# A change to a kernel

A Trainium2 kernel in raw Bass. Each change is traced through the code before it is run; then its result is given, and at the end why.

## The inputs

The reference program's inputs, by name, type and shape:

~~~text
x: float32 [8, 256, 1024]
ctx_4096: float32 [8, 256, 1024]
pos_BxS2: int32 [8, 256]
mask_BxSxS2_ik0: int32 [8, 256, 256]
L0_xattn_Wq: float32 [1024, 4096]
L0_xattn_Wk: float32 [1024, 1024]
L0_xattn_Wv: float32 [1024, 1024]
L0_xattn_Wo: float32 [4096, 1024]
L0_ffn_qweight: int32 [128, 1024]
L0_ffn_qzeros: int32 [8, 128]
L0_ffn_scales: float32 [8, 1024]
L0_ffn_bias: float32 [1024]
~~~

## The kernel

This version passes the check below. Parts that the changes do not touch are left out, as marked.

~~~python
from contextlib import ExitStack
import numpy as np
import concourse.bass as bass
from concourse import mybir
ALU = mybir.AluOpType
ACT = mybir.ActivationFunctionType
F32 = mybir.dt.float32
F32R = mybir.dt.float32r
I32 = mybir.dt.int32
U8 = mybir.dt.uint8
AX = mybir.AxisListType
P = 128
E = 1024
KT = E // P
B, S = 8, 256
H, KVH, D = 32, 8, 128
HD2 = D // 2
HALVES = 2
HB = B // HALVES
HT = HB * S
TT = HT // P
CT = 512
NW = 512
# ... lines 24 to 31 left out
BITS = 4
NIB = 32 // BITS
GS = 128
L_M1, L_M7, L_M5, L_M2, L_M6, A11, A22 = range(7)
M1, M7, M4, M5, M3, M2, M6 = range(7)
BK_S, BK_Q, BK_T, BK_O = (0, 4), 2, 4, 6
# ... lines 38 to 43 stand in the diff
    steps = np.arange(0, D, 2, dtype=np.float32) / np.float32(D)
    inv_freq = np.float32(1) / np.power(THETA, steps.astype(np.float64)).astype(np.float32)
    freqs = np.arange(MAX_POS, dtype=np.float32)[:, None] * inv_freq[None]
# ... lines 47 to 49 left out
def build(nc, x, ctx_t, x_tiles, x_pieces, pos, mask, wq, wk, wv, wo, qweight, qzeros, scales, bias, table, ident, out):
    x_rows = x.rearrange("b s e -> (b s) e").rearrange("(r p) e -> r p e", p=P)
    o_rows = out.rearrange("b s e -> (b s) e").rearrange("(r p) e -> r p e", p=P)
    mask_rows = mask.rearrange("(h b) (q p) k -> h p b q k", p=P, b=HB)
    with ExitStack() as stack:
        def sem(name):
            return stack.enter_context(nc.semaphore(name))
        def dram(name, shape):
            return nc.dram_tensor(name, shape, F32, kind="Internal").ap()
        def sb(name, shape, dt):
            return stack.enter_context(nc.sbuf_tensor(name, shape, dt))
        identity = sb("identity", [P, P], F32)
        xring = [sb(f"xring{i}", [P, E], F32) for i in range(2)]
        wraw = [sb(f"wraw{i}", [P, E], F32) for i in range(2)]
        idx = sb("idx", [P, 2 * TT], I32)
        idx_neg = sb("idx_neg", [P, 2 * TT], I32)
        stats = sb("stats", [P, 2 * TT, 2, 6], F32)
        mean_var = sb("mean_var", [P, 2 * TT, 2], F32)
        ln_tmp = sb("ln_tmp", [P, 4, 2 * TT], F32)
        inv_std = sb("inv_std", [P, 2 * TT], F32)
# ... lines 70 to 72 left out
        ps = stack.enter_context(nc.psum_tensor("ps", [P, 8, NW], F32))
        with ExitStack() as early:
            def sb_ab(name, shape, dt):
                return early.enter_context(nc.sbuf_tensor(name, shape, dt))
# ... lines 77 to 81 left out
            scores = sb_ab("scores", [P, HB * 2 * NW], F32)
            probs = sb_ab("probs", [P, 2, 2, 2, S], F32)
            rope_tmp = sb_ab("rope_tmp", [P, 2, NW], F32)
# ... lines 85 to 88 left out
            ahead = [sb_ab(f"ahead{i}", [P, E], F32) for i in range(2)]
        with ExitStack() as late:
            def sb_c(name, shape, dt):
# ... lines 92 to 103 stand in the diff
        xc_dram = dram("xc_scratch", [8, P, 2, CT])
# ... lines 105 to 110 stand in the diff
        probs_t = [q_t[:, 4096 + i * 2048:6144 + i * 2048].rearrange("p (l a k n) -> p l a k n", l=2, a=4, k=2)
                   for i in range(2)]
# ... lines 113 to 115 left out
        score_v = scores[:, 0:2 * E].rearrange("p (r j n) -> p r j n", r=2, j=2)
        squares = [scores[:, i * E:(i + 1) * E] for i in range(2)]
        mask_add = scores[:, 2 * E:4 * E].rearrange("p (b n) -> p b n", b=HB)
        cring = [scores[:, i * E:(i + 1) * E].rearrange("p (k c) -> p k c", k=KT) for i in range(2)]
        cring_wv = [scores[:, i * E:(i + 1) * E].rearrange("p (a c) -> p a c", a=2) for i in range(2)]
# ... lines 121 to 124 left out
        x_tile = [b.rearrange("p (k t) -> p k t", k=KT) for b in xbuf]
        next_raw = [b[:, :].rearrange("p (k t) -> p k t", k=2) for b in (*xring, *ahead)]
# ... lines 127 to 129 left out
        rope_half = [rope_tmp, s_buf[:, 0:2 * NW].rearrange("p (a n) -> p a n", a=2)]
        moments = [probs[:, :, :, :, :].rearrange("p a b c k -> p (a b c k)").rearrange("p (i t) -> p i t", i=2),
                   scores[:, 2 * E:4 * E].rearrange("p (i t) -> p i t", i=2)]
        moment_rows = o_buf[0:2 * TT, 0, 0, :, :].rearrange("t a k -> t (a k)").rearrange("t (i p) -> t i p", p=P)[:, 0:2, :]
        rope_q = o_buf[:, :, :, :, :].rearrange("p a b c k -> p a (b c k)").rearrange("p c (w t) -> p c w t", w=2)
# ... lines 135 to 144 stand in the diff
        x_in = [sem(f"x_in{i}") for i in range(4)]
        raw_in = [sem(f"raw_in{i}") for i in range(2)]
# ... lines 147 to 150 left out
        right_in = [sem(f"right_in{i}") for i in range(2)]
# ... lines 152 to 154 left out
        dense_in, bias_in = sem("dense_in"), sem("bias_in")
# ... lines 156 to 160 left out
        out_stored = sem("out_stored")
# ... lines 162 to 167 left out
        ln_chain, ln_var, ln_root, ln_ready = sem("ln_chain"), sem("ln_var"), sem("ln_root"), sem("ln_ready")
# ... lines 169 to 177 left out
        av_done, o_copied, comb_done = sem("av_done"), sem("o_copied"), sem("comb_done")
        left_hi, left_lo = sem("left_hi"), sem("left_lo")
# ... lines 180 to 189 stand in the diff
                lh, ll = left(k)
                rh, rl = right(k)
                eng.matmul(dst, lh, rh, start=(k == first), stop=False)
                eng.matmul(dst, lh, rl, start=False, stop=False)
                mm = eng.matmul(dst, ll, rh, start=False, stop=(k == last))
            return mm
        def hold(eng):
            eng.sem_inc(held, 1)
# ... lines 198 to 203 left out
        def row_tile(r):
            tset, half, bb, qt = r // 8, r // 4 % 2, r // 2 % 2, r % 2
            return (half * HB + bb * 2 + tset) * 2 + qt
        M_LEFT = (L_M1, L_M7, A22, L_M5, A11, L_M2, L_M6)
        RIGHT_SUMS = {M1: ALU.add, M7: ALU.add, M4: ALU.subtract, M3: ALU.subtract, M6: ALU.add}
        EVEN, ODD = 0, 8
        M_TO = {M1: ((ODD, 1, ALU.add),),
                M7: ((EVEN, 0, ALU.add),),
                M4: ((EVEN, 0, ALU.add), (ODD, 0, ALU.add)),
                M5: ((EVEN, 0, ALU.subtract), (EVEN, 1, ALU.add)),
                M3: ((EVEN, 1, ALU.add), (ODD, 1, ALU.add)),
                M2: ((ODD, 0, ALU.add), (ODD, 1, ALU.subtract)),
                M6: ((ODD, 1, ALU.add),)}
        def spared(m):
            return len(M_TO[m]) == 2, sum(len(M_TO[i]) == 2 for i in range(m))
        def rights_in(s):
            n = s // 2 + 1
            return (n + min(n, PAIRS // 2)) * 16
        def sums_before(s):
# ... lines 223 to 229 stand in the diff
            def load_ring(item):
                if item >= 2:
# ... lines 232 to 234 left out
                elif item >= C_WV0:
# ... lines 236 to 239 left out
            def load_head(i, src):
                if i >= 2:
                    sp.wait_ge(w_lo, i - 1)
                sp.dma_start(w_raw[i % 2], src).then_inc(raw_in[i % 2], 16)
            def load_rows(t):
                if t >= 2:
                    sp.wait_ge(ln_chain, 2 * t - 2)
                sp.dma_start(xring[t % 2][:, :], x_rows[t]).then_inc(x_in[t % 2], 16)
            def load_piece(i):
                if i < 2:
                    sp.wait_ge(ln_chain, 4 * TT)
# ... lines 251 to 378 left out
            def attention(G, half, first=False, last=False, switch=False):
                g, nh = (0, 1) if switch else (G - half * 8 + 1, half)
                for u8 in range(UPG):
# ... lines 382 to 391 left out
                    if 0 <= j < 2 and not last:
                        src = wq[(2 * (p + 2) + j) % H] if switch else wq[G * 4 + (2 * par + 4 + j - 32 * half)]
# ... lines 394 to 439 left out
            def load_right(s):
# ... lines 441 to 452 left out
                elif m == M4:
                    sp.dma_start(blocks, wo[p, :, :, 0:NW].rearrange("j d c -> d j c")).then_inc(right_in[s % 2], 16)
                elif m == M3:
                    sp.dma_start(blocks, wo[p, :, :, NW:E].rearrange("j d c -> d j c")).then_inc(right_in[s % 2], 16)
                elif m == M5:
                    sp.dma_start(raw[:, 0:NW], wo[p, 1, :, NW:E]).then_inc(right_in[s % 2], 16)
                else:
                    sp.dma_start(raw[:, 0:NW], wo[p, 0, :, 0:NW]).then_inc(right_in[s % 2], 16)
# ... lines 461 to 467 left out
            for s in range(4, STEPS):
# ... lines 469 to 475 left out
                if s < 20:
                    r = (s - 4 + 8) % 16
                    sp.dma_start(rows[:, r, :], x_rows[row_tile(r)]).then_inc(rows_in[r // 8], 16)
                if s == 20:
                    sp.dma_start(packed, qweight).then_inc(dense_in, 16)
                if s == 21:
# ... lines 482 to 503 stand in the diff
            def kv_bank(k):
                if k >= 4:
# ... lines 506 to 509 left out
                return ps[:, BK_KV[k % 4], :]
            def value_unit(k, items=None, first=False):
                t = k % TT
                bank = kv_bank(k)
                for i in range(KT):
# ... lines 515 to 518 left out
                    mm = products(pe, bank, lambda i: [act_v[:, l, i, t * P:(t + 1) * P] for l in range(2)],
                                  lambda i: [wv_parts[:, i, l, :] for l in range(2)], [i], 0, KT - 1)
                mm.then_inc(kv_done, 1)
            def key_unit(k, head):
# ... lines 523 to 525 left out
                products(pe, kv_bank(k), lambda i: [wq_t[:, head % 2, i, l, :] for l in range(2)],
                         lambda i: [act_v[:, l, i, c * CT:(c + 1) * CT] for l in range(2)],
                         range(KT), 0, KT - 1).then_inc(kv_done, 1)
            def table_fill(f):
# ... lines 530 to 534 left out
                for i in range(4):
                    mm = pe.transpose(ps[:, BK_T + f % 2, i * P:(i + 1) * P],
# ... lines 537 to 560 left out
            def query(pair, i, part, m, pieces=None):
# ... lines 562 to 566 left out
                for k0 in (4 * part, 4 * part + 2):
                    if pieces is not None:
                        pe.wait_ge(next_lo, pieces + k0 // 2 + 1)
                    mm = products(pe, ps[:, BK_Q + j, :], lambda k: [wq_t[:, j, k, l, :] for l in range(2)],
# ... lines 571 to 574 left out
            def score(G, u8, first=False, fresh=False):
# ... lines 576 to 585 left out
                for j in range(2):
                    for qt in range(2):
                        q0 = b % 2 * S + qt * P
                        mm = products(pe, ps[:, BK_S[u8 % 2] + j, qt * S:(qt + 1) * S],
# ... lines 590 to 606 left out
            def turn(u8):
# ... lines 608 to 613 left out
                for kt in range(2):
                    bank = ps[:, tail_bank(u8) + kt, :].rearrange("p (a n i) -> p n a i", a=4, n=4)
                    for j in range(2):
                        for qt in range(2):
                            mm = pe.transpose(bank[:, 2 * j + qt], probs[:, par, j, qt, kt * P:(kt + 1) * P], identity[:, :])
# ... lines 619 to 661 left out
            def block_step(m, p, s, slot):
                pe.wait_ge(left_lo, s + 1)
                pe.wait_ge(right_lo, s + 1)
                ends = isinstance(p, int) and p == PAIRS - 1
                begins = isinstance(p, int) and p == 0
                onto = m == M7
                for i in range(8):
                    if begins:
                        if m > 0:
                            pe.wait_ge(m_out, 8 * (m - 1) + i + 1)
# ... lines 672 to 677 left out
                    lh, ll = [a_parts[:, slot, l, i * P:(i + 1) * P] for l in range(2)]
                    rh, rl = [b_parts[:, slot, l, :] for l in range(2)]
                    dst = ps[:, i, :]
                    pe.matmul(dst, lh, rh, start=(begins and not onto), stop=False, skip_group_check=True)
                    pe.matmul(dst, lh, rl, start=False, stop=False, skip_group_check=True)
                    mm = pe.matmul(dst, ll, rh, start=False, stop=ends, skip_group_check=True)
                    if i == 7:
                        mm.then_inc(step_done, 1)
                    elif ends:
                        mm.then_inc(m_done, 1)
            for m in range(7):
                block_step(m, 0, m * PAIRS, 0)
                with pe.Fori(0, 7) as h:
# ... lines 691 to 726 stand in the diff
                act.wait_ge(c_in[item % 2], (item // 2 + 1) * 16)
                if C_WV1 <= item < C_H1 or item >= C_WV0:
                    a = item - (C_WV1 if item < C_H1 else C_WV0)
                    act.wait_ge(kv_done, V_H0_N0 + TT if item < C_H1 else V_H1_N1 + TT)
                    act.activation(wv_parts[:, 2 * a:2 * a + 2, 0, :], cring_wv[item % 2], ACT.Copy).then_inc(c_hi, 1)
# ... lines 732 to 735 left out
                act.activation(act_v[:, 0, :, t * P:(t + 1) * P], cring[item % 2], ACT.Copy).then_inc(c_hi, 1)
            def head_hi(i, count, freed=None):
# ... lines 738 to 740 left out
                act.activation(wq_t[:, i % 2, :, 0, :], w_raw[i % 2], ACT.Copy).then_inc(w_hi, 1)
            def value_hi(k):
# ... lines 743 to 745 left out
                act.activation(kv_out[k % 4][:, 0, :], ps[:, BK_KV[k % 4], :], ACT.Copy).then_inc(kv_hi, 1)
            def store_unit(k):
                act.wait_ge(kv_lo, k + 1)
                src = kv_out[k % 4].bitcast(F32)
                if is_value(k):
                    t = k % TT
                    n = 1 if V_H0_N1 <= k < K_H1 else 0
                    b, kt = (HB if k >= V_H1_N1 else 0) + t // 2, t % 2
                    dst = v_dram[b, :, kt, :, n * NW:(n + 1) * NW]
                else:
                    half, u = (0, k - K_H0) if k < V_H0_N1 else (1, k - K_H1)
                    dst = k_dram[u // 2, half * 2 + u % 2]
# ... lines 758 to 854 left out
            def tail_high(u8):
                act.wait_ge(tail_turned, u8 - 3)
                act.wait_ge(av_done, TAIL + (u8 - 5))
                for kt in range(2):
                    bank = (BK_Q if u8 < 7 else BK_S[1]) + kt
# ... lines 860 to 922 left out
                attention(G)
            attention(7, switch=True)
# ... lines 925 to 940 stand in the diff
                    else:
                        act.wait_ge(step_done, (m + 1) * PAIRS)
                    act.activation(spare[:, i, :], ps[:, i, :], ACT.Copy).then_inc(m_spared, 1)
            for s in range(2, STEPS):
                step_hi(s)
                if s % PAIRS == 0:
# ... lines 947 to 971 stand in the diff
            def ring_lo(item):
                dve.wait_ge(c_hi, item + 1)
                if C_WV1 <= item < C_H1 or item >= C_WV0:
                    a = item - (C_WV1 if item < C_H1 else C_WV0)
                    dst, hi, src = (wv_parts[:, 2 * a:2 * a + 2, 1, :], wv_parts[:, 2 * a:2 * a + 2, 0, :],
                                    cring_wv[item % 2])
                else:
                    t = item % TT if item < TT else item - C_H1
                    dst, hi, src = (act_v[:, 1, :, t * P:(t + 1) * P], act_v[:, 0, :, t * P:(t + 1) * P],
                                    cring[item % 2])
                dve.tensor_tensor(dst, src, hi.bitcast(F32), ALU.subtract).then_inc(c_lo, 1)
            def head_lo(i):
                dve.wait_ge(w_hi, i + 1)
                dve.tensor_tensor(wq_t[:, i % 2, :, 1, :], w_raw[i % 2], wq_t[:, i % 2, :, 0, :].bitcast(F32),
                                  ALU.subtract).then_inc(w_lo, 1)
            def value_lo(k):
                dve.wait_ge(kv_hi, k + 1)
                dve.tensor_tensor(kv_out[k % 4][:, 1, :], ps[:, BK_KV[k % 4], :], kv_out[k % 4][:, 0, :].bitcast(F32),
                                  ALU.subtract).then_inc(kv_lo, 1)
            def rotate(tmp, bank, c, done):
                dve.tensor_tensor(tmp[:, 0, :], ps[:, bank, :], rope[:, c, 0, :], ALU.mult)
                dve.tensor_tensor(tmp[0:HD2, 1, :], ps[HD2:D, bank, :], rope[HD2:D, c, 1, :], ALU.mult)
                dve.tensor_tensor(tmp[HD2:D, 1, :], ps[0:HD2, bank, :], rope[0:HD2, c, 1, :],
                                  ALU.mult).then_inc(done, 1)
# ... lines 996 to 1138 left out
            def step_lo(s):
                dve.wait_ge(left_hi, s + 1)
                dve.tensor_tensor(a_parts[:, s % 2, 1, :], xring[s % 2][:, :], a_parts[:, s % 2, 0, :].bitcast(F32),
                                   ALU.subtract).then_inc(left_lo, 1)
# ... lines 1143 to 1160 left out
            def tail_low(u8):
                for kt in range(2):
                    dve.wait_ge(tail_hi, 2 * (u8 - 4) + kt + 1)
                    bank = (BK_Q if u8 < 7 else BK_S[1]) + kt
                    hi, lo = [probs_t[u8 % 2][:, l, :, kt, :] for l in range(2)]
# ... lines 1166 to 1234 left out
            def product_out(m):
                two, before = spared(m)
                for i in range(8):
                    if two:
                        dve.wait_ge(m_spared, 8 * before + i + 1)
                    elif i < 7:
                        dve.wait_ge(m_done, 7 * m + i + 1)
                    else:
                        dve.wait_ge(step_done, (m + 1) * PAIRS)
                    base, n, op = M_TO[m][0]
                    dst = rows[:, base + i, n * NW:(n + 1) * NW]
                    if op == ALU.add:
                        dve.tensor_tensor(dst, ps[:, i, :], dst, ALU.add).then_inc(m_out, 1)
                    else:
                        dve.tensor_tensor(dst, dst, ps[:, i, :], ALU.subtract).then_inc(m_out, 1)
            def product_again(m, i):
                base, n, op = M_TO[m][1]
# ... lines 1252 to 1277 stand in the diff
                    if m == M1:
                        dve.wait_ge(rows_in[1], 8 * 16)
                    if m == M7:
                        dve.wait_ge(rows_in[0], 8 * 16)
                    product_out(m)
                step_lo(s)
                if s > PAIRS and 2 <= s % PAIRS < 6:
                    if spared(s // PAIRS - 1)[0]:
                        for i in range(2):
                            product_again(s // PAIRS - 1, 2 * (s % PAIRS - 2) + i)
# ... lines 1288 to 1333 stand in the diff
                for t in range(TT):
                    i = half * TT + t
                    pool.indirect_dma_start(gathered[:, t, :], None, table,
                                            bass.IndirectOffsetOnAxis(ap=idx[:, i:i + 1], axis=0)).then_inc(table_in, 16)
            def rope_sum(tmp, wait, value, done):
                pool.wait_ge(wait, value)
                pool.tensor_tensor(tmp[:, 0, :], tmp[:, 0, :], tmp[:, 1, :], ALU.add).then_inc(done, 1)
# ... lines 1341 to 1352 left out
            def centre_piece(i):
# ... lines 1354 to 1356 left out
                pool.tensor_tensor(x_pair[i % 4], x_pair[i % 4], mean, ALU.subtract).then_inc(x_centred, 1)
            def centre_tile(t):
                pool.wait_ge(x_in[t % 4], (10 if t % 4 < 2 else 2) * 16 + (t // 4 + 1) * 16)
                mean = moments[0][:, 0, t * P:(t + 1) * P].rearrange("p (a t) -> p a t", a=1).broadcast_to([P, KT, P])
                pool.tensor_tensor(x_tile[t % 4], x_tile[t % 4], mean, ALU.subtract).then_inc(x_centred, 1)
# ... lines 1362 to 1382 left out
            def turned_lo(G, u8):
                pool.wait_ge(pt_hi, G * UPG + (u8 + 1))
                hi, lo = [probs_t[u8 % 2][:, l, :, :, :].rearrange("p a k n -> p (a k n)") for l in range(2)]
# ... lines 1386 to 1398 left out
            def step_lo(s):
                pool.wait_ge(right_hi, s + 1)
                pool.tensor_tensor(b_parts[:, s % 2, 1, :], wraw[s % 2][:, 0:NW], b_parts[:, s % 2, 0, :].bitcast(F32),
                                  ALU.subtract).then_inc(right_lo, 1)
            def right_summed(s):
# ... lines 1404 to 1407 left out
                one, two = wraw[s % 2][:, 0:NW], wraw[s % 2][:, NW:E]
                if m == M4:
                    one, two = two, one
                pool.tensor_tensor(wraw[s % 2][:, 0:NW], one, two, RIGHT_SUMS[m]).then_inc(right_sum, 1)
            def attention(G, first=False, last=False):
                for u8 in range(UPG):
# ... lines 1414 to 1427 left out
                    if last and u8 in (5, 6):
                        step_lo(u8 - 5)
# ... lines 1430 to 1434 left out
                attention(G)
            attention(7)
# ... lines 1437 to 1442 stand in the diff
                if s + 1 < STEPS:
                    right_summed(s + 1)
# ... lines 1445 to 1454 stand in the diff
    x = np.asarray(inputs["x"])
    tiles = x.reshape(HALVES * TT, P, KT, P)[:TT].transpose(0, 3, 2, 1)
    pieces = x.reshape(HALVES, 2, CT, KT // 2, 2, P)[1].transpose(0, 2, 4, 3, 1).reshape(KT, P, 2, CT)
    laid = {**inputs, "x_tiles": tiles, "x_pieces": pieces}
    a = {name: np.asarray(laid[name]) for name in _INS}
    a["ctx_4096"] = a["ctx_4096"].reshape(HALVES * TT, P, KT, P).transpose(0, 3, 2, 1)
    a["pos_BxS2"] = a["pos_BxS2"].reshape(HALVES * TT, P).T
    a["L0_xattn_Wq"] = a["L0_xattn_Wq"].reshape(KT, P, H, D).transpose(2, 1, 0, 3)
    a["L0_xattn_Wk"] = a["L0_xattn_Wk"].reshape(KT, P, KVH, D).transpose(2, 1, 0, 3)
# ... lines 1464 to 1479 left out
~~~

## The check

Each version is built for the chip and then run in the instruction-level simulator with its race detector on. The run must end, and the outputs must be finite and agree with the reference within bounds. A version can fail by a data race, a semaphore race, a deadlock, NaN or inf, wrong values, a read of memory that it has not written, or a refusal by the build. The simulator fills memory that was never written with NaN and refuses most reads of bytes that still belong to an earlier tile. The race detector takes semaphore waits and drains, with what follows from them, as order. Queue order serves between TensorE's matmuls and transposes, except in the row-tile case below; on another engine it does not order a compute instruction's write after an earlier compute instruction's read, whatever the distance. It also counts as data races, when nothing orders them, two engines on one PSUM bank and 32-partition quadrant, reads included; two matmuls from different row tiles of one tiling mode into one bank and quadrant; and two Pool instructions in which different Q7 cores both read or both write the same 16 partitions, the cores being counted from each operand's start partition. A wait on an engine's compute instruction covers its earlier compute instructions. Most reads of SBUF or PSUM bytes last written under another tensor's name are refused, padding included.

## Change 1, to the kernel above

~~~diff
--- before.py
+++ after.py
@@ -38,6 +38,9 @@
 BK_KV = (6, 7, 0, 1)
 UNITS_A = 64
 V_H0_N0, K_H0, V_H0_N1, V_H1_N1, K_H1, V_H1_N0 = 0, 8, 24, 32, 40, 56
+D_M1, D_M2, D_M6, D_M7, D_M4, D_M5, D_M3 = range(7)
+D_RIGHT = (4, 5, 1, 2, 3, 0, 6)
+KS = KT // 2
 TILES = ((0, 0), (1, 0), (0, 1), (1, 1))
 C_H0, C_WV1, C_H1, C_WV0 = 0, 8, 12, 20
 def rope_table():
@@ -92,12 +95,14 @@
                 return late.enter_context(nc.sbuf_tensor(name, shape, dt))
             a_parts = sb_c("a_parts", [P, 2, 2, E], F32R)
             b_parts = sb_c("b_parts", [P, 2, 2, NW], F32R)
-            dense = sb_c("dense", [P, 4, E], F32)
+            left_c = sb_c("left_c", [P, KS, E], F32)
             rows = sb_c("rows", [P, 16, E], F32)
-            w_parts = sb_c("w_parts", [P, KT, 2, E], F32R)
-            zero_words = sb_c("zero_words", [P, E // NIB], I32)
+            turned = sb_c("turned", [P, 8 * E], F32)
+            left_b = sb_c("left_b", [P, KS, E], F32)
+            left_m = sb_c("left_m", [P, 2, E], F32)
             bias_rows = sb_c("bias_rows", [P, E], F32)
             spare = sb_c("spare", [P, 8, NW], F32)
+            xn = sb_c("xn", [P, 4, E], F32)
         k_dram = dram("k_scratch", [KVH, B // 2, P, 2, CT])
         v_dram = dram("v_scratch", [B, P, 2, 2, KVH * D])
         mean_dram = dram("mean_scratch", [2, HALVES * HT])
@@ -105,6 +110,8 @@
         rope_dram = dram("rope_scratch", [HALVES, 2, P, 2, CT])
         left_dram = dram("left_scratch", [7, HALVES * PAIRS, P, 2, S])
         sq_dram = dram("sq_scratch", [4, P, 4, S])
+        y_dram = dram("y_scratch", [2, KT, P, E])
+        w_dram = dram("w_scratch", [KS, P, 7, NW])
         act_v = act_t[:, :].rearrange("p (l k t) -> p l k t", l=2, k=KT)
         wv_parts = q_t[:, :].rearrange("p (k l c) -> p k l c", k=KT, l=2)
         q_parts = q_t[:, 0:4096].rearrange("p (c j l t) -> p c j l t", c=2, j=2, l=2)
@@ -135,10 +142,14 @@
         s_sums = s_buf[:, :].rearrange("p (o t) -> p o t", o=5)
         w_raw = [b[:, :].rearrange("p (k d) -> p k d", k=KT) for b in wraw]
         mask_i = o_buf[:, :, :, :, :].bitcast(I32).rearrange("p a b c k -> p a b c k")
-        packed, scale_rows = dense[:, 0, :].bitcast(I32), dense[:, 1, :]
-        zeros_f, w_full = dense[:, 2, :].bitcast(I32), dense[:, 3, :]
-        xn = [dense[:, i, :] for i in range(4)]
-        x2t = [a_parts[:, i, :, :].rearrange("p l (k t) -> p l k t", k=KT) for i in range(2)]
+        packed, scale_rows = turned[:, 0:E].bitcast(I32), turned[:, E:2 * E]
+        zeros_f = turned[:, 2 * E:3 * E].bitcast(I32)
+        w_pair = turned[:, 3 * E:5 * E].rearrange("p (h c) -> p h c", h=2)
+        w_sums = turned[:, 5 * E:7 * E].rearrange("p (o c) -> p o c", o=4)
+        zero_words = turned[:, 7 * E:7 * E + E // NIB].bitcast(I32)
+        turned_v = turned[:, :].rearrange("p (b k r i) -> p r k b i", b=4, k=KT, r=8)
+        turned_s = turned[:, :].rearrange("p (b k n) -> p k b n", b=4, k=KT)
+        main = [left_m[:, 0, :], left_m[:, 1, :], xring[0][:, :], xring[1][:, :]]
         ident_in, pos_in, mask_in = sem("ident_in"), sem("pos_in"), sem("mask_in")
         c_in = [sem(f"c_in{i}") for i in range(2)]
         wv_in = [sem(f"wv_in{i}") for i in range(4)]
@@ -180,10 +191,15 @@
         right_sum, right_hi, right_lo = sem("right_sum"), sem("right_hi"), sem("right_lo")
         step_done, m_done, m_out = sem("step_done"), sem("m_done"), sem("m_out")
         m_spared, m_added = sem("m_spared"), sem("m_added")
-        z_step, dq_step, wf_full, wf_hi, wf_lo = sem("z_step"), sem("dq_step"), sem("wf_full"), sem("wf_hi"), sem("wf_lo")
-        y_norm, y_done, y_hi, y_lo = sem("y_norm"), sem("y_done"), sem("y_hi"), sem("y_lo")
+        c_ld, b_ld, m_ld = [[sem(f"{n}_ld{k}") for k in range(KS)] for n in "cbm"]
+        w_made, w_summed, w_stored = sem("w_made"), sem("w_summed"), sem("w_stored")
+        y_norm, y_pool, y_turned, even_stored = sem("y_norm"), sem("y_pool"), sem("y_turned"), sem("even_stored")
+        odd_stored = [sem(f"odd_stored{k}") for k in range(KS)]
+        s1_made, left_summed, c_less = sem("s1_made"), sem("left_summed"), sem("c_less")
+        d_copied, d_out, u_added, biased, biased_v = (sem("d_copied"), sem("d_out"), sem("u_added"), sem("biased"),
+                                                      sem("biased_v"))
+        z_step, dq_step = sem("z_step"), sem("dq_step")
         held = sem("held")
-        ffn_done, ffn_added, biased = sem("ffn_done"), sem("ffn_added"), sem("biased")
         block = stack.enter_context(nc.Block())
         def products(eng, dst, left, right, ks, first, last):
             for k in ks:
@@ -223,7 +239,25 @@
             m, p = s // PAIRS, s % PAIRS
             return sum(PAIRS for i in range(m) if i in RIGHT_SUMS) + (p if m in RIGHT_SUMS else 0)
         STEPS = 7 * PAIRS
-        DENSE_AT = (25, 28, 34, 37, 40, 43, 54, 57)
+        DENSE_AT = (25, 27, 35, 37, 43, 45, 54, 56)
+        SUMS_AT = (28, 38, 46, 57)
+        EVEN_AT = (91, 92, 93, 94, 95, 102, 103, 104)
+        BIAS_AT = (93, 94, 95, 96, 101, 104, 107, 110)
+        END = STEPS + 7 * KS
+        def dense_part(s):
+            return (s - STEPS) // KS, (s - STEPS) % KS
+        def dense_left(d, k):
+            if d == D_M1:
+                return left_c[:, k, :]
+            return left_b[:, k, :] if d == D_M5 else main[k]
+        def bank_ready(eng, d, i):
+            if i < 7:
+                eng.wait_ge(m_done, 7 * (7 + d) + i + 1)
+            else:
+                eng.wait_ge(step_done, STEPS + (d + 1) * KS)
+        def store_turned(eng, tset, kt, a, done):
+            eng.dma_start(y_dram[tset, kt].rearrange("(b i) (a n) -> a i b n", b=4, a=4)[a],
+                          turned_s[32 * a:32 * a + 32, kt]).then_inc(done, 16)
         @block.sync
         def _(sp):
             sp.dma_start(identity[:, :], ident).then_inc(ident_in, 16)
@@ -482,22 +516,76 @@
                     sp.dma_start(scale_rows, scales.rearrange("r (a n) -> r a n", a=1).broadcast_to([KT, P // KT, E])
                                  ).then_inc(dense_in, 16)
                 if s == 22:
-                    sp.dma_start(zero_words[:, :],
+                    sp.dma_start(zero_words,
                                  qzeros.rearrange("g (a w) -> g a w", a=1).broadcast_to([KT, P // KT, E // NIB])
                                  ).then_inc(dense_in, 16)
                 if s == 23:
                     sp.dma_start(bias_rows[:, :], bias.rearrange("(a n) -> a n", a=1).broadcast_to([P, E])
                                  ).then_inc(bias_in, 16)
-            for r in range(16):
-                if r < 15:
-                    sp.wait_ge(ffn_added, 2 * r + 2)
-                    sp.dma_start(o_rows[row_tile(r)], rows[:, r, :]).then_inc(out_stored, 16)
-                else:
-                    for n in range(2):
-                        sp.wait_ge(ffn_added, 2 * r + n + 1)
-                        sp.dma_start(o_rows[row_tile(r)][:, n * NW:(n + 1) * NW], rows[:, r, n * NW:(n + 1) * NW]
-                                     ).then_inc(out_stored, 16)
-            sp.wait_ge(out_stored, 17 * 16)
+                if s - 5 in SUMS_AT:
+                    k = SUMS_AT.index(s - 5)
+                    sp.wait_ge(w_summed, 4 * k + 4)
+                    sp.dma_start(w_dram[k, :, 0:4, :], w_sums).then_inc(w_stored, 16)
+                    sp.dma_start(w_dram[k, :, 4, :], w_pair[:, 0, 0:NW]).then_inc(w_stored, 16)
+                    sp.dma_start(w_dram[k, :, 5:7, :], w_pair[:, 1, :].rearrange("p (o c) -> p o c", o=2)
+                                 ).then_inc(w_stored, 16)
+                if 107 <= s < 111:
+                    sp.wait_ge(y_turned, 8)
+                    for kt in (2 * (s - 107), 2 * (s - 107) + 1):
+                        for a in range(4):
+                            store_turned(sp, 0, kt, a, even_stored)
+            def dense_right(s):
+                d, k = dense_part(s)
+                sp.wait_ge(right_lo, s - 1)
+                sp.dma_start(wraw[s % 2][:, 0:NW], w_dram[k, :, D_RIGHT[d], :]).then_inc(right_in[s % 2], 16)
+            def dense_main(s, tset, kt, free):
+                sp.wait_ge(left_lo, free)
+                sp.dma_start(main[s % KS], y_dram[tset, kt]).then_inc(m_ld[s % KS], 16)
+            def store_half(r, n):
+                sp.dma_start(o_rows[row_tile(r)][:, n * NW:(n + 1) * NW], rows[:, r, n * NW:(n + 1) * NW]
+                             ).then_inc(out_stored, 16)
+            sp.wait_ge(even_stored, 32 * 16)
+            sp.wait_ge(w_stored, 12 * 16)
+            for s in range(STEPS, END):
+                d, k = dense_part(s)
+                if d == D_M1:
+                    sp.dma_start(left_c[:, k, :], y_dram[0, k]).then_inc(c_ld[k], 16)
+                elif d == D_M2:
+                    dense_main(s, 0, KS + k, s - 3)
+                elif d == D_M6:
+                    if k == 0:
+                        dense_right(s)
+                        sp.wait_ge(y_turned, 16)
+                        for j in range(2):
+                            for kt in (j, KS + j):
+                                for a in range(4):
+                                    store_turned(sp, 1, kt, a, odd_stored[j])
+                    sp.wait_ge(odd_stored[k], 8 * 16)
+                    dense_main(s, 1, k, s - 3)
+                    sp.dma_start(left_b[:, k, :], y_dram[1, KS + k]).then_inc(b_ld[k], 16)
+                elif d == D_M7:
+                    dense_main(s, 1, k, s - 3)
+                elif d == D_M4:
+                    dense_main(s, 1, KS + k, s - 3)
+                elif d == D_M3:
+                    dense_main(s, 0, KS + k, s - 7)
+                if s != STEPS + D_M6 * KS:
+                    dense_right(s)
+                if d == D_M4:
+                    for i in (2 * k, 2 * k + 1):
+                        sp.wait_ge(d_out, i + 1)
+                        store_half(i, 0)
+                if d == D_M3:
+                    for i in (2 * k, 2 * k + 1):
+                        sp.wait_ge(d_out, 24 + i + 1)
+                        store_half(8 + i, 0)
+            for i in range(8):
+                sp.wait_ge(d_out, 32 + i + 1)
+                store_half(8 + i, 1)
+            for i in range(8):
+                sp.wait_ge(d_out, 40 + i + 1)
+                store_half(i, 1)
+            sp.wait_ge(out_stored, 32 * 16)
         @block.tensor
         def _(pe):
             pe.wait_ge(ident_in, 16)
@@ -691,36 +779,31 @@
                     block_step(m, None, h * 2 + (m * PAIRS + 1), 1)
                     block_step(m, None, h * 2 + (m * PAIRS + 2), 0)
                 block_step(m, PAIRS - 1, m * PAIRS + PAIRS - 1, 1)
-            def y_fill(f):
-                r = f // 2
-                pe.wait_ge(y_norm, r + 1)
-                if f < 2:
-                    pe.wait_ge(m_out, 48 + f + 1)
-                else:
-                    pe.wait_ge(y_lo, f - 1)
-                for i in range(4):
-                    k = 4 * (f % 2) + i
-                    mm = pe.transpose(ps[:, f % 2, i * P:(i + 1) * P], xn[r % 4][:, k * P:(k + 1) * P], identity[:, :])
-                mm.then_inc(y_done, 1)
-            def dense(r):
-                pe.wait_ge(y_lo, 2 * r + 2)
-                for n in range(2):
-                    bank = 2 + 2 * (r % 2) + n
-                    if r < 2:
-                        pe.wait_ge(m_out, 48 + bank + 1)
-                    else:
-                        pe.wait_ge(ffn_added, 2 * (r - 2) + n + 1)
-                    products(pe, ps[:, bank, :], lambda k: [x2t[r % 2][:, l, k, :] for l in range(2)],
-                             lambda k: [w_parts[:, k, l, n * NW:(n + 1) * NW] for l in range(2)],
-                             range(KT), 0, KT - 1).then_inc(ffn_done, 1)
-            pe.wait_ge(wf_lo, KT)
-            for f in range(4):
-                y_fill(f)
-            for r in range(16):
-                dense(r)
-                if r + 2 < 16:
-                    y_fill(2 * (r + 2))
-                    y_fill(2 * (r + 2) + 1)
+            def dense_step(s):
+                d, k = dense_part(s)
+                pe.wait_ge(left_lo, s + 1)
+                pe.wait_ge(right_lo, s + 1)
+                onto = d in (D_M2, D_M4, D_M3)
+                for i in range(8):
+                    if k == 0:
+                        if d == D_M1:
+                            pe.wait_ge(m_out, 48 + i + 1)
+                        elif d == D_M2:
+                            pe.wait_ge(d_copied, i + 1)
+                        else:
+                            pe.wait_ge(d_out, 8 * (d - 2) + i + 1)
+                    lh, ll = [a_parts[:, s % 2, l, i * P:(i + 1) * P] for l in range(2)]
+                    rh, rl = [b_parts[:, s % 2, l, :] for l in range(2)]
+                    dst = ps[:, i, :]
+                    pe.matmul(dst, lh, rh, start=(k == 0 and not onto), stop=False, skip_group_check=True)
+                    pe.matmul(dst, lh, rl, start=False, stop=False, skip_group_check=True)
+                    mm = pe.matmul(dst, ll, rh, start=False, stop=(k == KS - 1), skip_group_check=True)
+                    if i == 7:
+                        mm.then_inc(step_done, 1)
+                    elif k == KS - 1:
+                        mm.then_inc(m_done, 1)
+            for s in range(STEPS, END):
+                dense_step(s)
         @block.scalar
         def _(act):
             def ring_hi(item):
@@ -925,16 +1008,13 @@
             with act.Fori(8, 15) as G:
                 attention(G)
             attention(15, last=True)
-            def dense_hi(i):
-                if i == 0:
+            def product_copied(m, n):
+                if n > 0:
+                    act.wait_ge(m_added, 8 * n)
+                else:
                     for s in range(2):
                         act.wait_ge(o_stored[s], 32 * 32)
                     act.wait_ge(sums_stored, 64 * 16)
-                act.wait_ge(wf_full, i + 1)
-                act.activation(w_parts[:, i, 0, :], w_full, ACT.Copy).then_inc(wf_hi, 1)
-            def product_copied(m, n):
-                if n > 0:
-                    act.wait_ge(m_added, 8 * n)
                 for i in range(8):
                     if i < 7:
                         act.wait_ge(m_done, 7 * m + i + 1)
@@ -947,25 +1027,40 @@
                     two, n = spared(s // PAIRS - 1)
                     if two:
                         product_copied(s // PAIRS - 1, n)
-                if s - 1 in DENSE_AT:
-                    dense_hi(DENSE_AT.index(s - 1))
-                if s == 92:
+                if s == 90:
                     act.wait_ge(ln_var, 2)
                     act.activation(ln_tmp[:, 1, 0:8], ln_tmp[:, 0, 0:8], ACT.Sqrt).then_inc(ln_root, 1)
-            def dense_fill_hi(f):
-                r, k = f // 2, 4 * (f % 2)
-                act.wait_ge(y_done, f + 1)
-                if r < 2:
-                    act.wait_ge(step_done, STEPS - 1 + r)
+            def dense_hi(s):
+                d, k = dense_part(s)
+                act.wait_ge(step_done, s - 1)
+                if d == D_M1:
+                    act.wait_ge(c_ld[k], 16)
+                elif d in (D_M2, D_M4):
+                    act.wait_ge(m_ld[k], (1 if d == D_M2 else 4) * 16)
+                elif d == D_M5:
+                    act.wait_ge(s1_made, k + 1)
                 else:
-                    act.wait_ge(ffn_done, 2 * (r - 1))
-                act.activation(x2t[r % 2][:, 0, k:k + 4, :], ps[:, f % 2, :].rearrange("p (k t) -> p k t", k=4),
-                               ACT.Copy).then_inc(y_hi, 1)
-            for f in range(32):
-                dense_fill_hi(f)
-                if f == 11:
+                    act.wait_ge(left_summed, (0, 0, 0, KS, 0, 0, 2 * KS)[d] + k + 1)
+                act.activation(a_parts[:, s % 2, 0, :].rearrange("p (r a i) -> p a r i", r=8, a=4),
+                               dense_left(d, k).rearrange("p (a r i) -> p a r i", r=8, a=4), ACT.Copy).then_inc(left_hi, 1)
+                act.wait_ge(right_in[s % 2], rights_in(s))
+                act.activation(b_parts[:, s % 2, 0, :], wraw[s % 2][:, 0:NW], ACT.Copy).then_inc(right_hi, 1)
+            for s in range(STEPS, END):
+                dense_hi(s)
+                if s == STEPS + 2:
                     act.wait_ge(ln_var, 3)
                     act.activation(ln_tmp[:, 1, 8:16], ln_tmp[:, 0, 8:16], ACT.Sqrt).then_inc(ln_root, 1)
+                if s == STEPS + KS:
+                    act.wait_ge(m_added, 32)
+                    for i in range(8):
+                        bank_ready(act, D_M1, i)
+                        act.activation(spare[:, i, :], ps[:, i, :], ACT.Copy).then_inc(d_copied, 1)
+                if s == STEPS + KS + 2:
+                    act.wait_ge(y_turned, 16)
+                    for j in range(2, KS):
+                        for kt in (j, KS + j):
+                            for a in range(4):
+                                store_turned(act, 1, kt, a, odd_stored[j])
         @block.vector
         def _(dve):
             chain = [0]
@@ -1252,26 +1347,26 @@
                 dst = rows[:, base + i, n * NW:(n + 1) * NW]
                 dve.tensor_tensor(dst, dst, spare[:, i, :], op).then_inc(m_added, 1)
             def dense_full(i):
-                if i > 0:
-                    dve.wait_ge(wf_lo, i)
-                dve.tensor_scalar(w_full.bitcast(I32), packed, BITS * i, 2 ** BITS - 1, ALU.logical_shift_right,
-                                  ALU.bitwise_and).then_inc(dq_step, 1)
+                w = w_pair[:, i % 2, :]
+                if i % 2 == 0 and i > 0:
+                    dve.wait_ge(w_stored, 3 * i // 2 * 16)
+                dve.tensor_scalar(w.bitcast(I32), packed, BITS * (i // 2 + KS * (i % 2)), 2 ** BITS - 1,
+                                  ALU.logical_shift_right, ALU.bitwise_and).then_inc(dq_step, 1)
                 dve.wait_ge(dq_step, 2 * i + 1)
-                dve.tensor_tensor(w_full, w_full.bitcast(I32), zeros_f, ALU.subtract).then_inc(dq_step, 1)
+                dve.tensor_tensor(w, w.bitcast(I32), zeros_f, ALU.subtract).then_inc(dq_step, 1)
                 dve.wait_ge(dq_step, 2 * i + 2)
-                dve.tensor_tensor(w_full, w_full, scale_rows, ALU.mult).then_inc(wf_full, 1)
-            def dense_lo(i):
-                dve.wait_ge(wf_hi, i + 1)
-                dve.tensor_tensor(w_parts[:, i, 1, :], w_full, w_parts[:, i, 0, :].bitcast(F32),
-                                  ALU.subtract).then_inc(wf_lo, 1)
-            def y_normalize(r):
-                if r >= 4:
-                    dve.wait_ge(y_done, 2 * (r - 4) + 2)
-                dve.tensor_scalar(xn[r % 4].rearrange("p (j r) -> p j r", j=NIB),
+                dve.tensor_tensor(w, w, scale_rows, ALU.mult).then_inc(w_made, 1)
+            def y_normalize(eng, dst, r, done):
+                eng.tensor_scalar(dst.rearrange("p (j r) -> p j r", j=NIB),
                                   rows[:, r, :].rearrange("p (r j) -> p j r", j=NIB),
-                                  mean_var[:, r, 0:1], inv_std[:, r:r + 1], ALU.subtract, ALU.mult).then_inc(y_norm, 1)
+                                  mean_var[:, r, 0:1], inv_std[:, r:r + 1], ALU.subtract, ALU.mult).then_inc(done, 1)
+            def turn_row(src, r):
+                dve.transpose(turned_v[:, r % 8], src.rearrange("p (k b i) -> p k b i", k=KT, b=4)).then_inc(y_turned, 1)
             def row_stats(r):
                 tile_stats(r, rows[:, r, :])
+            def half_stats(r, n):
+                dve.bn_stats(stats[:, r, n, :], rows[:, r, n * NW:(n + 1) * NW]).then_inc(ln_chain, 1)
+                chain[0] += 1
             for s in range(2, STEPS):
                 if s % PAIRS == 1 and s > PAIRS:
                     m = s // PAIRS - 1
@@ -1288,46 +1383,99 @@
                 if s == 24:
                     dve.wait_ge(dense_in, 48)
                     for i in range(NIB):
-                        dve.tensor_scalar(zeros_f.rearrange("p (w i) -> p w i", i=NIB)[:, :, i], zero_words[:, :],
+                        dve.tensor_scalar(zeros_f.rearrange("p (w i) -> p w i", i=NIB)[:, :, i], zero_words,
                                           BITS * i, 2 ** BITS - 1, ALU.logical_shift_right,
                                           ALU.bitwise_and).then_inc(z_step, 1)
                 if s == 25:
                     dve.wait_ge(z_step, NIB)
                 if s in DENSE_AT:
                     dense_full(DENSE_AT.index(s))
-                if s - 1 in DENSE_AT:
-                    dense_lo(DENSE_AT.index(s - 1))
                 if 82 <= s < 90:
                     row_stats(s - 82)
-                if s == 92:
+                if s == 90:
                     inverse_std(1, 0, 8)
-                if 94 <= s < 98:
-                    y_normalize(s - 94)
-            product_out(M6)
-            def dense_fill_lo(f):
-                r, k = f // 2, 4 * (f % 2)
-                dve.wait_ge(y_hi, f + 1)
-                dve.tensor_tensor(x2t[r % 2][:, 1, k:k + 4, :], ps[:, f % 2, :].rearrange("p (k t) -> p k t", k=4),
-                                  x2t[r % 2][:, 0, k:k + 4, :].bitcast(F32), ALU.subtract).then_inc(y_lo, 1)
-            for f in range(4):
-                dense_fill_lo(f)
-            for r in range(16):
-                if 1 <= r < 4:
-                    for t in range(5 + 3 * r, min(8 + 3 * r, 16)):
-                        row_stats(t)
-                if r == 4:
+                if s in EVEN_AT:
+                    r = EVEN_AT.index(s)
+                    if r == 0:
+                        dve.wait_ge(w_stored, 12 * 16)
+                    if r >= 4:
+                        dve.wait_ge(y_turned, r - 3)
+                    y_normalize(dve, xn[:, r % 4, :], r, y_norm)
+                    dve.wait_ge(y_norm, r + 1)
+                    turn_row(xn[:, r % 4, :], r)
+                if 102 <= s < 110:
+                    half_stats(8 + s - 102, 0)
+            def dense_lo(s):
+                d, k = dense_part(s)
+                dve.wait_ge(left_hi, s + 1)
+                hi, lo = [a_parts[:, s % 2, l, :].rearrange("p (r a i) -> p a r i", r=8, a=4) for l in range(2)]
+                dve.tensor_tensor(lo, dense_left(d, k).rearrange("p (a r i) -> p a r i", r=8, a=4), hi.bitcast(F32),
+                                  ALU.subtract).then_inc(left_lo, 1)
+            def dense_sum(s):
+                d, k = dense_part(s)
+                if d == D_M6:
+                    dve.wait_ge(s1_made, k + 1)
+                    dve.tensor_tensor(main[k], left_b[:, k, :], left_c[:, k, :], ALU.subtract).then_inc(left_summed, 1)
+                elif d == D_M7:
+                    dve.wait_ge(m_ld[k], 3 * 16)
+                    dve.tensor_tensor(main[k], left_c[:, k, :], main[k], ALU.subtract).then_inc(left_summed, 1)
+                elif d == D_M5:
+                    dve.tensor_tensor(left_c[:, k, :], left_c[:, k, :], left_b[:, k, :], ALU.subtract).then_inc(c_less, 1)
+                elif d == D_M3:
+                    dve.wait_ge(c_less, k + 1)
+                    dve.wait_ge(m_ld[k], 5 * 16)
+                    dve.tensor_tensor(main[k], main[k], left_c[:, k, :], ALU.add).then_inc(left_summed, 1)
+            def dense_out(d):
+                for i in range(8):
+                    bank_ready(dve, d, i)
+                    if d == D_M6:
+                        dve.wait_ge(d_copied, i + 1)
+                        dst = spare[:, i, :]
+                    elif d == D_M2:
+                        dve.wait_ge(biased, i + 1)
+                        dst = rows[:, EVEN + i, 0:NW]
+                    elif d == D_M3:
+                        dve.wait_ge(u_added, 16 + i + 1)
+                        dst = rows[:, EVEN + i, NW:E]
+                    elif d == D_M4:
+                        dve.wait_ge(u_added, 8 + i + 1)
+                        dst = rows[:, ODD + i, 0:NW]
+                    else:
+                        dve.wait_ge(u_added, i + 1)
+                        dst = rows[:, ODD + i, NW:E]
+                    dve.tensor_tensor(dst, ps[:, i, :], dst, ALU.add).then_inc(d_out, 1)
+            for s in range(STEPS, END):
+                d, k = dense_part(s)
+                if k == 1:
+                    if d == D_M1:
+                        product_out(M6)
+                    elif d > D_M2:
+                        dense_out(d - 1)
+                dense_lo(s)
+                if s + 1 < END:
+                    dense_sum(s + 1)
+                if s == STEPS + 1:
+                    for r in range(8, 16):
+                        dve.wait_ge(m_out, 48 + r - 8 + 1)
+                        half_stats(r, 1)
+                elif s == STEPS + 2:
                     inverse_std(2, 8, 8)
-                for n in range(2):
-                    dve.wait_ge(ffn_done, 2 * r + n + 1)
-                    if n == 0:
-                        dve.wait_ge(biased, r + 1)
-                    dst = rows[:, r, n * NW:(n + 1) * NW]
-                    dve.tensor_tensor(dst, ps[:, 2 + 2 * (r % 2) + n, :], dst, ALU.add).then_inc(ffn_added, 1)
-                if r + 2 < 16:
-                    dense_fill_lo(2 * (r + 2))
-                    dense_fill_lo(2 * (r + 2) + 1)
-                if r + 4 < 16:
-                    y_normalize(r + 4)
+                elif s == STEPS + 3:
+                    dve.wait_ge(even_stored, 32 * 16)
+                    for r in range(8, 12):
+                        y_normalize(dve, xn[:, r % 4, :], r, y_norm)
+                elif s == STEPS + 4:
+                    for r in range(8, 12):
+                        dve.wait_ge(y_norm, r + 1)
+                        turn_row(xn[:, r % 4, :], r)
+                elif s == STEPS + 5:
+                    for r in range(12, 16):
+                        dve.wait_ge(y_pool, r - 11)
+                        turn_row(left_b[:, r % 4, :], r)
+                elif s in (STEPS + 6, STEPS + 7):
+                    for r in (2 * (s - STEPS), 2 * (s - STEPS) + 1):
+                        dve.tensor_tensor(rows[:, r, :], rows[:, r, :], bias_rows[:, :], ALU.add).then_inc(biased_v, 1)
+            dense_out(D_M3)
         @block.gpsimd
         def _(pool):
             def gather(half):
@@ -1437,6 +1585,23 @@
             with pool.Fori(8, 15) as G:
                 attention(G)
             attention(15, last=True)
+            def weight_sum(k, j):
+                if j == 0:
+                    pool.wait_ge(w_made, 2 * k + 2)
+                r11, r12 = w_pair[:, 0, 0:NW], w_pair[:, 0, NW:E]
+                r21, r22 = w_pair[:, 1, 0:NW], w_pair[:, 1, NW:E]
+                one, two = ((r12, r11), (r22, w_sums[:, 0, :]), (r22, r12), (r21, w_sums[:, 1, :]))[j]
+                if j in (1, 3):
+                    pool.wait_ge(w_summed, 4 * k + j)
+                pool.tensor_tensor(w_sums[:, j, :], one, two, ALU.subtract).then_inc(w_summed, 1)
+            def add_bias(r):
+                if r == 0:
+                    pool.wait_ge(bias_in, 16)
+                pool.tensor_tensor(rows[:, r, :], rows[:, r, :], bias_rows[:, :], ALU.add).then_inc(biased, 1)
+            def y_normalize(eng, dst, r, done):
+                eng.tensor_scalar(dst.rearrange("p (j r) -> p j r", j=NIB),
+                                  rows[:, r, :].rearrange("p (r j) -> p j r", j=NIB),
+                                  mean_var[:, r, 0:1], inv_std[:, r:r + 1], ALU.subtract, ALU.mult).then_inc(done, 1)
             right_summed(2)
             for s in range(2, STEPS):
                 step_lo(s)
@@ -1445,10 +1610,50 @@
                 if s in (3, 4, 6, 7):
                     q = 62 + (s - 3) // 3
                     combine(q, q % 2, s % 3)
-            pool.wait_ge(bias_in, 16)
-            for r in range(16):
-                pool.wait_ge(y_norm, r + 1)
-                pool.tensor_tensor(rows[:, r, :], rows[:, r, :], bias_rows[:, :], ALU.add).then_inc(biased, 1)
+                for j in range(4):
+                    if s - j in SUMS_AT:
+                        weight_sum(SUMS_AT.index(s - j), j)
+                if s in BIAS_AT:
+                    r = BIAS_AT.index(s)
+                    pool.wait_ge(y_norm, r + 1)
+                    add_bias(r)
+            def first_sum(k):
+                pool.wait_ge(m_ld[k], 2 * 16)
+                pool.wait_ge(b_ld[k], 16)
+                pool.tensor_tensor(left_b[:, k, :], left_b[:, k, :], main[k], ALU.add).then_inc(s1_made, 1)
+            def add_second(i, dst):
+                pool.wait_ge(d_out, 8 + i + 1)
+                pool.tensor_tensor(dst, dst, spare[:, i, :], ALU.add).then_inc(u_added, 1)
+            for s in range(STEPS, END):
+                d, k = dense_part(s)
+                step_lo(s)
+                if s == STEPS + 2:
+                    pool.wait_ge(ln_ready, 3)
+                    for r in range(12, 14):
+                        y_normalize(pool, left_b[:, r % 4, :], r, y_pool)
+                elif s == STEPS + 3:
+                    for r in range(14, 16):
+                        y_normalize(pool, left_b[:, r % 4, :], r, y_pool)
+                elif STEPS + 4 <= s < STEPS + 8:
+                    pool.wait_ge(y_norm, 8 + s - STEPS - 3)
+                    add_bias(8 + s - STEPS - 4)
+                elif s == STEPS + 8:
+                    first_sum(0)
+                    first_sum(1)
+                elif s in (STEPS + 9, STEPS + 10):
+                    first_sum(s - STEPS - 7)
+                elif d == D_M7:
+                    if k == 0:
+                        pool.wait_ge(biased, 12)
+                        pool.wait_ge(biased_v, 4)
+                    for i in (2 * k, 2 * k + 1):
+                        add_second(i, rows[:, ODD + i, NW:E])
+                elif d == D_M4:
+                    for i in (2 * k, 2 * k + 1):
+                        add_second(i, rows[:, ODD + i, 0:NW])
+                elif d == D_M5:
+                    for i in (2 * k, 2 * k + 1):
+                        add_second(i, rows[:, EVEN + i, NW:E])
 _INS = ["x", "ctx_4096", "x_tiles", "x_pieces", "pos_BxS2", "mask_BxSxS2_ik0", "L0_xattn_Wq", "L0_xattn_Wk", "L0_xattn_Wv",
         "L0_xattn_Wo", "L0_ffn_qweight", "L0_ffn_qzeros", "L0_ffn_scales", "L0_ffn_bias"]
 def laid_out(inputs):
~~~

### Trace

1. The hunks, in order.
 - Constants: the `D_*` order, `D_RIGHT`, `KS` = 4.
 - Late SBUF tensors: `dense`, `w_parts` and `zero_words` leave; `left_c`, `turned`, `left_b`, `left_m` and `xn` arrive.
 - DRAM: `y_dram` and `w_dram` arrive.
 - Views: `packed`, `w_pair`, `w_sums`, `zero_words`, `turned_v`, `turned_s` and `main` lie over `turned`, `left_m` and `xring`.
 - Semaphores: the `wf_*`, `y_done/hi/lo` and `ffn_*` groups leave; about thirty arrive.
 - Helpers: `DENSE_AT`, `SUMS_AT`, `EVEN_AT`, `BIAS_AT`, `END`, `bank_ready`, `store_turned`.
 - SP: stores of weight sums and turned rows, dense loads, half-row output stores.
 - PE: `dense_step` over eight banks replaces the 16-row dense loop.
 - ACT: `dense_hi`, the `spare` copies of D_M1, and stores for j = 2, 3.
 - DVE: two-slot dequantisation, normalisation, transposes, left sums, `dense_out`.
 - Pool: weight sums, bias, normalisation of rows 12 to 15, `first_sum`, `add_second`.

2. Output accounting. DVE calls `dense_out(d - 1)` at k = 1 for d = M6, M7, M4, M5, M3, then `dense_out(D_M3)`. This gives `d_out` 1-8 for M2, 9-16 for M6, 17-24 for M7, 25-32 for M4, 33-40 for M5 and 41-48 for M3. SP stores the EVEN left halves at `i + 1`, the ODD left halves at `24 + i + 1`, the ODD right halves at `32 + i + 1` and the EVEN right halves at `40 + i + 1`. There are four groups of 8 stores, and the last wait is `32 * 16`. The counts agree.

3. Does PE overwrite a bank too early? At k = 0 of d = M2 it waits `d_copied, i + 1`. At M6 it waits `8 * 0 + i + 1`, the M2 result; at M3 (d = 6) it waits `32 + i + 1`, the M5 result. `onto` covers M2, M4 and M3, which keep `start=False` and add to M1, M7 and M5. The Trainium skill's PSUM page says that a matmul without `first_mm` adds where the bit is set, and that VectorE and ScalarE reads leave the bits alone. The accumulation closes.

4. Can Pool and DVE block each other? Pool at D_M7, k = 0 finishes `step_lo(s)`, then waits `d_out, 8 + i + 1`. DVE reaches `dense_out(D_M6)` before its `dense_lo` of D_M7, k = 1, and needs only PE's completed D_M6 and `d_copied`. No later Pool step feeds that. `dense_out(D_M7)` at D_M4, k = 1 wants `u_added` 1-8, all posted during D_M7. `dense_out(D_M3)` wants 17-24, posted in D_M5. No cycle appears here.

5. The dequantised weights. For i = 0 and 1 the shifts are 0 and 16; for i = 2 and 3 they are 4 and 20; the last pair uses 12 and 28. The pair starting at i = 2 waits `w_stored` for 3 * 16, and the last, i = 6, for 9 * 16. SP stores pair 0 at s = 33 and DVE refills at s = 35; pair 3 is summed from s = 57 and stored at s = 62. `w_stored` ends at 12 * 16, and DVE waits for that before `turned` is reused. Dependent Pool differences wait on `w_summed`. This closes.

6. Row counts. `even_stored` gets 8 kt times 4 parts, the awaited 32. Each `odd_stored[k]` gets 2 kt times 4 parts, the awaited 8. `y_turned` ends at 16. Rows 12 to 15 are normalised by Pool into `left_b`, whose slots are overwritten by DMA only after `y_turned` 16. Bias on rows 12 to 15 follows DVE's `y_pool` waits; bias on rows 8 to 11 follows `y_norm`. `biased` reaches 12 and `biased_v` 4 before additions into ODD rows. These close.

7. The transpose operands. `turned_v` and its source are F32 SBUF on 32-element blocks, and the later DMA takes each 32-partition slice from dim 0 of the access pattern. Nothing in the printed lines makes this a partition step in a later dim.

8. Space, in bytes per partition. HT = 4 * 256 = 1024 and TT = 8. Late tensors after the change:
 - `a_parts` 2 * 2 * 1024 * 4 = 16384
 - `b_parts` 2 * 2 * 512 * 4 = 8192
 - `left_c` 4 * 1024 * 4 = 16384
 - `rows` 16 * 1024 * 4 = 65536
 - `turned` 8 * 1024 * 4 = 32768
 - `left_b` 16384
 - `left_m` 8192
 - `bias_rows` 4096
 - `spare` 8 * 512 * 4 = 16384
 - `xn` 16384
 The sum is 200704.

9. The tensors held in the outer stack are alive beside these: `identity` 512, `xring` 8192, `wraw` 8192, `idx` and `idx_neg` 64 each, `stats` 16 * 2 * 6 * 4 = 768, `mean_var` 128, `ln_tmp` 4 * 16 * 4 = 256, `inv_std` 64. That is 18240. The printed total is 218944, and lines 70-72 can only add to it.

10. What is the limit? The Trainium skill's SBUF page gives 224 KiB active on trn2, about 208 KiB usable after the 16 KiB reserved for DMA descriptors. 208 KiB is 212992 bytes. The printed tensors exceed it by 5952 bytes.

11. Is that count consistent with the passing version? Its late set is 16384 + 8192 + 16384 (`dense`) + 65536 + 65536 (`w_parts`) + 512 (`zero_words`) + 4096 + 16384 = 193024. With 18240 this is 211264, which leaves 1728 bytes under 212992. The old layout fits and the new one, 7680 bytes larger, does not.

12. Does overlaying rescue it? `early` closes before `late` opens, so its bytes are already reused. The new views over `turned` allocate nothing. `xn`, formerly a view of `dense`, is now its own 16384-byte tensor. All ten late tensors are live in one stack, so no two share bytes. The Pool queue also issues `indirect_dma_start`, which by the DMA page needs the descriptor rings in SBUF, so the reserve is in use.

13. Weighing. The synchronisation that was traced holds together. The allocation is decided at build time, ahead of any race or value. The likely outcome is a refusal for lack of SBUF space; the remaining doubt is whether the builder reserves exactly the 16 KiB.

Verdict before the run: the build refuses it (chance of passing: 24 in 100).

### Result

The version deadlocked.

~~~text
DeadlockException: Deadlock detected!
simulate(): machine quiescent with 13 timeline(s) still parked — deadlock:
  Core 0: ACT waits for DVE, DVE waits for PL, PL waits for ACT.
  The program has branches, so an instruction said to be still to come may never run.
  Core 0: ACT is stuck at I-9671 (Activation, kernel.py:1044): left_summed (Sem245) is 0 and must be >= 1. DVE I-12176 (TensorTensor, kernel.py:1418) would add 1, but DVE is stuck at it; 11 more instructions would add to it.
  Core 0: DVE is stuck at I-12176 (TensorTensor, kernel.py:1418): s1_made (Sem244) is 0 and must be >= 1. PL I-13526 (TensorTensor, kernel.py:1623) would add 1, but comes 2 instructions after I-13523, where PL is stuck; 3 m
~~~

## Trying a fix

ACT waits for `left_summed` 1, DVE for `s1_made` 1, and Pool is stuck at I-13523, two instructions before the `s1_made` producer; the message is cut before Pool's own line. Step 4 began its search at D_M7. At STEPS + 8 (D_M6, k = 0), `dense_hi` waits `left_summed` 1 before posting `right_hi`. DVE posts that count in `dense_sum(STEPS + 8)`, after `s1_made` 1. Pool runs `step_lo(STEPS + 8)`, which needs `right_hi` STEPS + 9, before `first_sum(0)`. The cycle is set off by placing `first_sum(0)` under `elif s == STEPS + 8`. A repair must run it before that `step_lo`; the end of STEPS + 7 keeps ACT and DVE unchanged. `first_sum(1)` to `first_sum(3)` already run one step ahead of their use.

~~~diff
--- before.py
+++ after.py
@@ -1638,6 +1638,7 @@
                     pool.wait_ge(y_norm, 8 + s - STEPS - 3)
                     add_bias(8 + s - STEPS - 4)
+                    if s == STEPS + 7:
+                        first_sum(0)
                 elif s == STEPS + 8:
-                    first_sum(0)
                     first_sum(1)
                 elif s in (STEPS + 9, STEPS + 10):
~~~

`first_sum(0)` now needs `m_ld[0]` 32 and `b_ld[0]` 16. SP issues both after `right_lo` STEPS + 7, `y_turned` 16, `odd_stored[0]` and `left_lo` STEPS + 5, none of which depends on `left_summed`. Counts and space stay the same, and the sum keeps its data waits. The new risk is Pool waiting earlier, but its `step_lo(STEPS + 7)` is already done. A later race or wrong value that the deadlock hid remains possible. Chance of passing: 80 in 100.

The patched version passed the check.

The run confirms that first sums placed a step ahead end the deadlock and that the check finds no fault behind it; the patched version was not run on a chip. The patch cures the order with no new wait or count. Under ACT's order it gives up no freedom: `right_hi` STEPS + 9 already stood behind `left_summed` 1 and so behind `first_sum(0)` and its loads. `dense_hi` still places left waits before `right_hi`, so that order is another place to mend. The try's "A repair must run it before that `step_lo`" is therefore too strict: by the printed lines, posting `right_hi` ahead of the left wait would also break the cycle.

## Why change 1 failed

The deciding rule comes from the code: an engine runs its stream in order, so an increment that stands behind a wait cannot help to satisfy that wait. The Trainium skill's page on debugging hangs lists unsatisfiable semaphore waits as a cause, so a chip would hang too (not run). Before the change, Pool's tail waited for `bias_in` and `y_norm` alone and split no operand copied by ACT; in the earlier steps `right_summed(s + 1)` already ran one step ahead.

The trace in hindsight. Step 4 is where it went wrong. It asked about Pool and DVE from D_M7 on and closed with "No cycle appears here". It never visited D_M6, k = 0, nor put ACT in the loop. Writing the streams of all three engines side by side for that step shows the circle. Step 13's "The synchronisation that was traced holds together" left that step out.

Steps 10, 11 and 13 turned the SBUF page's "≈208 KiB usable" into a refusal at 212992 bytes. The sums 200704, 18240 and 218944 recount correctly, but the kernel was built and simulated, so the builder did not enforce that limit here. The printed total, 218944, is above the page's usable figure but below its 224 KiB active, 229376 bytes, so the 16 KiB reserve was probably not charged against these tensors as the trace assumed. The patched version has the same tensors, as the repair allocates nothing. The counts in steps 2, 3, 5 and 6 stand.

To carry over. When a change makes one engine wait for what another computes, write out the order of waits and increments of every engine on the chain, at the first trip of each phase and wherever that order changes. Check that no wait stands ahead of an increment on which its own producer depends.
